# A change to a kernel

A Trainium2 kernel in raw Bass. Each change is traced through the code before it is run; then its result is given, and at the end why.

## The inputs

From the reference program:

~~~python
kernel_name = 'mk_hybrid_d1_jaxref_r4_739cc8'
~~~

The reference program's inputs, by name, type and shape:

~~~text
L0_attn_a_x: float32 [8, 512, 256]
L0_attn_a_attn_W: float32 [256, 512]
L0_attn_a_attn_b: float32 [512]
L0_attn_a_freq_W: float32 [512, 64]
L0_attn_a_freq_b: float32 [64]
L0_attn_a_out_W: float32 [128, 256]
L0_attn_a_out_b: float32 [256]
L0_attn_a_proj_W: float32 [256, 256]
L0_attn_a_proj_b: float32 [256]
L0_attn_a_identity: float32 [256]
L0_attn_b_Wq: float32 [256, 256]
L0_attn_b_Wk: float32 [256, 256]
L0_attn_b_Wv: float32 [256, 256]
L0_attn_b_Wo: float32 [256, 256]
L0_attn_b_gamma: float32 [16]
L0_attn_b_beta: float32 [16]
L0_ffn_Wg: float32 [256, 1024]
L0_ffn_bg: float32 [1024]
L0_ffn_Wu: float32 [256, 1024]
L0_ffn_bu: float32 [1024]
L0_ffn_Wd: float32 [1024, 256]
L0_ffn_bd: float32 [256]
L0_ffn_Wq: float32 [256, 512]
L0_ffn_keys: float32 [4, 64, 2, 64]
L0_ffn_down_embed: float32 [1024, 256]
L0_ffn_up_embed: float32 [1024, 256]
~~~

## The kernel

This version passes the check below. Parts that the changes do not touch are left out, as marked.

~~~python
from contextlib import ExitStack
import math
import concourse.bass as bass
from concourse import mybir
F32 = mybir.dt.float32
F32R = mybir.dt.float32r
BF16 = mybir.dt.bfloat16
U16 = mybir.dt.uint16
I16 = mybir.dt.int16
I32 = mybir.dt.int32
ACT = mybir.ActivationFunctionType
ALU = mybir.AluOpType
AX = mybir.AxisListType
P = 128
B, T, C = 8, 512, 256
KC = C // P
TJ = T // P
NF = 64
SHIFTS = [1 << s for s in range(9)]
# ... lines 20 to 33 left out
for _name, _n in (("v", C), ("z", C), ("proj", C), ("bd", C), ("f", P), ("gq", P), ("gz", P), ("id", P)):
# ... lines 35 to 41 left out
class ScanSignals:
    def __init__(self, sem, tag):
        self.all = [sem(f"{tag}_{n}") for n in (
# ... lines 45 to 52 left out
class FfnSignals:
    def __init__(self, sem, tag):
        self.all = [sem(f"{tag}_{n}") for n in (
# ... lines 56 to 64 left out
class AttnSignals:
    def __init__(self, sem, tag):
        self.all = [sem(f"{tag}_{n}") for n in (
# ... lines 68 to 77 left out
def spread(ap, axis, n):
    out = ap.unsqueeze(axis)
    shape = list(out.shape)
    shape[axis] = n
    return out.to_broadcast(shape)
def setup(nc, w, io, sem):
    with ExitStack() as ctx:
        def tmp(name, shape, dt=F32):
            return ctx.enter_context(nc.sbuf_tensor(name, shape, dt))
        bank = [ctx.enter_context(nc.psum_tensor(f"setup_bank{i}", [P, 512], F32)) for i in range(4)]
# ... lines 88 to 158 left out
        for half in range(2):
            fw = [freqw[:, 2 * half + k, :] for k in range(KC)]
            cols = slice(half * NF, (half + 1) * NF)
            jobs.append(([(outwT[:, k, :], fw[k]) for k in range(KC)], P, w.gz[:, cols], 1.0 / TURN))
# ... lines 163 to 165 left out
            for name, col in (("gz", bo_col), ("gq", bq_col)):
                at = BIAS[name][0] + half * NF
                jobs.append(([(col[:, k:k + 1], fw[k]) for k in range(KC)], 1, brow[0:1, at:at + NF], 1.0 / TURN))
            if half == 0:
# ... lines 170 to 173 left out
        for q in range(2):
            for h in range(H):
                rows = slice(q * NKEYS, (q + 1) * NKEYS)
# ... lines 177 to 181 left out
        with nc.Block() as block:
            @block.sync
            def _(sp):
# ... lines 185 to 206 left out
            def _(pool):
# ... lines 208 to 212 left out
                pool.memset(w.first_ones[:, 0:T], 1.0)
                pool.memset(w.first_ones[:, T:2 * T], 0.0).then_inc(bias_cleared, 1)
                pool.wait_ge(bias_cleared, 2)
                pool.memset(w.first_ones[0:3, T:2 * T], 1.0)
# ... lines 217 to 226 left out
                pool.tensor_copy(w.identb[:], w.ident[:])
# ... lines 228 to 242 left out
            def _(pe):
                pe.wait_ge(loaded, 16 * len(loads))
                pe.wait_ge(ident_ready, 1)
                for n, (products, m, dst, scale) in enumerate(jobs):
                    if n >= 4:
                        pe.wait_ge(job_out, n - 3)
                    width = products[0][1].shape[-1] if products[0][1] is not None else P
                    out = bank[n % 4][0:m, 0:width]
                    if products[0][1] is None:
# ... lines 252 to 260 left out
            def _(act):
                act.wait_ge(steps, 4 + 2 * H)
                act.activation(w.selb[:], w.sel[:], ACT.Copy)
# ... lines 264 to 267 left out
            def _(dve):
# ... lines 269 to 277 left out
                    dve.wait_ge(chain, at + 4)
                    dve.tensor_copy(parts[0:1, 2, cols], b).then_inc(chain, 1)
                f0 = BIAS["f"][0]
                dve.wait_ge(rows_loaded, 16 * len(bias_rows))
                dve.tensor_scalar(brow[0:1, f0:f0 + NF], fq_row[:], 1.0 / TURN, None, ALU.mult).then_inc(chain, 1)
                dve.tensor_scalar(brow[0:1, f0 + NF:f0 + 2 * NF], fq_row[:], 1.0 / TURN, 0.25,
                                  ALU.mult, ALU.add).then_inc(chain, 1)
                dve.wait_ge(chain, 2)
                split_biases(slice(0, NGIVEN), 0)
                for n, (products, m, dst, scale) in enumerate(jobs):
                    width = products[0][1].shape[-1] if products[0][1] is not None else P
                    dve.wait_ge(job_done, n + 1)
                    src = bank[n % 4][0:m, 0:width]
                    if len(dst.shape) == 4:
                        src = src.rearrange("p (i q l) -> p i q l", q=LQ, l=NHI)
                    if scale == 1.0:
                        dve.tensor_copy(dst, src).then_inc(job_out, 1)
                    else:
                        dve.tensor_scalar(dst, src, scale, None, ALU.mult).then_inc(job_out, 1)
                dve.wait_ge(job_out, len(jobs))
                split_biases(slice(NGIVEN, NBIAS), 1)
def add_bias(pe, w, out, name, g, times=1):
    a, b = BIAS[name]
    rows = slice(32 * g, 32 * g + 32)
    parts = spread(w.bias3[rows, a:b], 1, times) if times > 1 else w.bias3[rows, a:b]
    return pe.matmul(out, w.ones3[rows, :], parts, start=True, stop=True)
def scan_attention(nc, w, sem):
    with ExitStack() as ctx:
        def tmp(name, shape, dt=F32):
            return [ctx.enter_context(nc.sbuf_tensor(f"{name}{lane}", shape, dt)) for lane in range(2)]
        def psum(name, n):
            return [ctx.enter_context(nc.psum_tensor(f"{name}{lane}", [P, n], F32)) for lane in range(2)]
        zb, gb, fb = psum("zb", 4 * C), psum("gb", 4 * P), psum("fb", T)
        stats, mv, rstd = tmp("a_stats", [P, TJ, 6]), tmp("a_mv", [P, TJ, 2]), tmp("a_rstd", [P, TJ])
        xn = tmp("a_xn", [P, TJ, C])
        y = tmp("a_y", [P, TJ, C])
        xT = tmp("a_xT", [P, KC, T])
        v = tmp("a_v", [P, TJ, C])
        gs = tmp("a_gs", [P, 2 * TJ, 2, NF])
        whole, turns, wave = tmp("a_whole", [P, T]), tmp("a_turns", [P, T]), tmp("a_wave", [P, T])
        pause, idle = tmp("a_pause", [P, 1]), tmp("a_idle", [P, 1])
        peak, scale = tmp("a_peak", [P, TJ]), tmp("a_scale", [P, TJ, 2])
        S = w.scan_signals
        NS = len(SHIFTS)
        ROUNDS = B // 2
        def twice(g):
            return spread(g[:].rearrange("p (q n) -> p q n", n=NF), 2, 2)
        def nth(i, per_lane, k, lane):
            return i * (2 * per_lane) + 2 * k + lane + 1
        def halves(i, s, lane, half):
            return i * (4 * (NS + 1)) + 4 * s + 2 * lane + half + 1
        with nc.Block() as block:
            @block.vector
            def _(dve):
                for b in range(B):
                    dve.wait_ge(w.x_loaded[b], 16)
                def moments(r):
                    for l in range(2):
                        for j in range(TJ):
                            dve.bn_stats(stats[l][:, j, :], w.x[:, bass.ds(r * 2 * TJ + l * TJ + j, 1), :]
                                         ).then_inc(S.stats_ready, 1)
                        dve.wait_ge(S.stats_ready, r * (2 * TJ) + (l + 1) * TJ + START)
                        dve.memset(pause[l][:], 0.0)
                        for j in range(TJ):
                            dve.bn_aggr(mv[l][:, j, :], stats[l][:, j, :]).then_inc(S.mv_ready, 1)
                def normalise(r):
                    for l in range(2):
                        dve.wait_ge(S.rstd_ready, nth(r, 1, 0, l) + START)
                        for j in range(TJ):
                            dve.tensor_scalar(xn[l][:, j, :], w.x[:, bass.ds(r * 2 * TJ + l * TJ + j, 1), :],
                                              mv[l][:, j, 0:1], rstd[l][:, j:j + 1],
                                              ALU.subtract, ALU.mult).then_inc(S.xn_ready, 1)
                def a_round(i, last):
                    for l in range(2):
                        dve.wait_ge(S.z_psum, halves(i, 0, l, 1) + START)
                        dve.tensor_copy(gs[l][:], twice(gb[l])).then_inc(S.gs_ready, 1)
                    for s in range(NS):
                        for l in range(2):
                            dve.wait_ge(S.whole_ready, nth(i, NS, s, l) + START)
                            dve.scalar_tensor_tensor(out=turns[l][:], in0=whole[l][:], scalar=MAGIC, in1=fb[l][:],
# ... lines 358 to 364 stand in the diff
                            dve.wait_ge(S.peak_ready, i * (4 * NS) + 4 * s + 2 * l + 2 + START)
                            dve.tensor_scalar(peak[l][:], peak[l][:], 1e-6, None, ALU.add).then_inc(S.peak_eps, 1)
                            dve.wait_ge(S.peak_eps, nth(i, NS, s, l) + START)
                            dve.reciprocal(scale[l][:], spread(peak[l][:], 2, 2)).then_inc(S.scale_ready, 1)
                            dve.wait_ge(S.scale_ready, nth(i, NS, s, l) + START)
                            if s < NS - 1:
                                by = spread(spread(scale[l][:].rearrange("p j q -> p (j q)"), 2, 2), 3, NF)
                                dve.tensor_tensor(gs[l][:], twice(gb[l]), by, ALU.mult).then_inc(S.gs_ready, 1)
                            else:
                                dve.wait_ge(S.v_ready, nth(i, 1, 0, l) + START)
                                for j in range(TJ):
                                    dve.scalar_tensor_tensor(out=y[l][:, j, :], in0=zb[l][:, j * C:(j + 1) * C],
                                                             scalar=scale[l][:, j, 0:1], in1=v[l][:, j, :],
                                                             op0=ALU.mult, op1=ALU.mult).then_inc(S.y_ready, 1)
                        if not last and s == 2:
                            moments(i + 1)
                        if not last and s == 4:
                            normalise(i + 1)
                    for l in range(2):
                        dve.wait_ge(S.proj_psum, nth(i, 1, 0, l) + START)
                        xs = w.x[:, bass.ds((i * 2 + l) * TJ, TJ), :].rearrange("p j c -> p (j c)")
                        dve.tensor_tensor(xs, zb[l][:], xs, ALU.add).then_inc(S.x_added, 1)
                moments(0)
                normalise(0)
                with dve.Fori(0, ROUNDS - 1) as i:
                    a_round(i, last=False)
                a_round(ROUNDS - 1, last=True)
            @block.gpsimd
            def _(pool):
                with pool.Fori(0, ROUNDS) as i:
                    for l in range(2):
                        pool.wait_ge(S.mv_ready, i * (2 * TJ) + (l + 1) * TJ + START)
                        pool.wait_ge(S.xn_ready, i * (2 * TJ) + START)
                        pool.tensor_tensor(rstd[l][:], mv[l][:, :, 1], w.eps[:, 0:TJ], ALU.add).then_inc(S.var_eps, 1)
                        pool.wait_ge(S.var_eps, nth(i, 1, 0, l) + START)
                        pool.tensor_tensor(rstd[l][:], rstd[l][:], w.minus_half[:, 0:TJ], ALU.pow
                                           ).then_inc(S.rstd_ready, 1)
            @block.tensor
            def _(pe):
                def turn_to(l, src, out):
                    for k in range(KC):
                        for j in range(TJ):
                            mm = pe.transpose(out[:, k * T + j * P:k * T + (j + 1) * P],
                                              src[:, j, k * P:(k + 1) * P], w.ident[:])
                    return mm
                def token_biases(l, bz, bg):
                    for n in range(2):
                        add_bias(pe, w, zb[l][:, n * T:(n + 1) * T], bz, n, 2)
                    if bg is not None:
                        add_bias(pe, w, gb[l][:], bg, 2, TJ)
                def tokens(l, lhsT, rz, rg, done):
                    for j in range(TJ):
                        for out, n, r in ((gb[l], P, rg), (zb[l], C, rz)):
# ... lines 418 to 424 stand in the diff
                    for l in range(2):
                        pe.wait_ge(S.xn_ready, i * (2 * TJ) + (l + 1) * TJ + START)
                        pe.wait_ge(S.x_added, i * 2 + START)
                        turn_to(l, xn[l], zb[l]).then_inc(S.xT_psum, 1)
                    for l in range(2):
                        pe.wait_ge(S.xT_ready, nth(i, 2, 0, l) + START)
                        token_biases(l, "v", "gq")
# ... lines 432 to 437 stand in the diff
                            for j in range(TJ):
                                width = min(P, T - j * P - n)
                                if width > 0:
                                    prev = gs[l][:, 2 * j].rearrange("p d n -> p (d n)")
                                    pe.matmul(fb[l][:, j * P + n:j * P + n + width], prev, w.ident[:, 0:width],
                                              start=False, stop=False, is_transpose=width == P, skip_group_check=True)
                            for j in range(TJ):
                                own = gs[l][:, 2 * j + 1].rearrange("p d n -> p (d n)")
# ... lines 446 to 456 stand in the diff
                        pe.wait_ge(S.y_ready, i * (2 * TJ) + (l + 1) * TJ + START)
                        turn_to(l, y[l], zb[l]).then_inc(S.y_psum, 1)
                    for l in range(2):
                        pe.wait_ge(S.xT_ready, nth(i, 2, 1, l) + START)
                        token_biases(l, "proj", None)
                        tokens(l, [xT[l][:, k, :] for k in range(KC)], [w.wproj[:, k, :] for k in range(KC)],
                               None, None).then_inc(S.proj_psum, 1)
            @block.scalar
            def _(act):
                with act.Fori(0, ROUNDS) as i:
                    act.activation(idle[0][:], w.eps[:, 0:1], ACT.Sin)
                    for l in range(2):
                        act.wait_ge(S.xT_psum, nth(i, 1, 0, l) + START)
                        act.activation(xT[l][:].rearrange("p k t -> p (k t)"), zb[l][:], ACT.Copy).then_inc(S.xT_ready, 1)
                    for l in range(2):
                        act.wait_ge(S.z_psum, halves(i, 0, l, 1) + START)
                        act.activation(v[l][:].rearrange("p j c -> p (j c)"), zb[l][:], ACT.Copy).then_inc(S.v_ready, 1)
                    for s in range(NS):
                        for l in range(2):
                            act.wait_ge(S.f_psum, nth(i, NS, s, l) + START)
                            act.activation(whole[l][:], fb[l][:], ACT.Copy, bias=MAGIC).then_inc(S.whole_ready, 1)
                        for l in range(2):
                            act.wait_ge(S.turns_ready, nth(i, NS, s, l) + START)
                            act.activation(wave[l][:], turns[l][:], ACT.Sin, scale=-SIN_SCALE).then_inc(S.wave_ready, 1)
                    for l in range(2):
                        act.wait_ge(S.y_psum, nth(i, 1, 0, l) + START)
                        act.activation(xT[l][:].rearrange("p k t -> p (k t)"), zb[l][:], ACT.Copy).then_inc(S.xT_ready, 1)
def experts_ffn(nc, w, io, sem, tag):
    with ExitStack() as ctx:
        def tmp(name, shape, dt=F32):
            return ctx.enter_context(nc.sbuf_tensor(f"{tag}_{name}", shape, dt))
        def psum(name, n):
            return ctx.enter_context(nc.psum_tensor(f"{tag}_{name}", [P, n], F32))
        G = TJ * H
        UNITS = 2 * FC
        two, acc = [psum(f"two{n}", 1024) for n in range(3)], psum("acc", TJ * C)
        stats, mv = tmp("stats", [P, TJ, 6]), tmp("mv", [P, TJ, 2])
        rstd, shift = tmp("rstd", [P, TJ]), tmp("shift", [P, TJ])
        xn = tmp("xn", [P, TJ, C])
        hot_x = xn[:].rearrange("p j c -> p (j c)").bitcast(BF16).rearrange("p (g r i) -> p g r i", g=G, i=KPH)
        wgu = [tmp("wg", [P, 2, KC, DCD], F32R), tmp("wu", [P, 2, KC, DCD], F32R)]
        E = tmp("E", [P, 2, H, T])
        mid = tmp("mid", [P, 4, T])
        gate = tmp("gate", [P, 2, T])
        reach = tmp("reach", [P, FC, T])
        hT = tmp("hT", [P, 2, KC, T], F32R)
        sim_row = tmp("sim", [P, TJ * 512])
        sim = sim_row[:].rearrange("p (t q h k) -> p t q h k", q=2, h=H, k=NKEYS)
        scoreT, digitsT = tmp("scoreT", [P, LQ, T]), tmp("digitsT", [P, LQ, T], BF16)
        digits = tmp("digits", [P, LQ, TJ, H, 2 * NHI], BF16)
        over_cols = tmp("over_cols", [P, TJ, 32])
        whole_gu = [mid[:].rearrange("p f t -> p (f t)"), E[:, 1].rearrange("p h t -> p (h t)")]
        mixed = [mid[:, 0, :], mid[:, 1, :]]
        pairs = [gate[:], mid[:, 2:4, :]]
        hot_y = [E[:, 0, 2 * n:2 * n + 2].rearrange("p h t -> p (h t)").bitcast(BF16).rearrange(
            "p (h k j) -> p h k j", h=H, j=KPH) for n in range(2)]
        scores = scoreT[:].rearrange("p q (t h r) -> p q t h r", h=H, r=2 * NHI)
        ranking = digitsT[:].rearrange("p q t -> p (q t)").bitcast(F32).rearrange("p (n g i) -> p n g i", g=G, i=KPH)
        top, below, expo = ranking[:, 0:2], ranking[:, 2:4], ranking[:, 4:6]
        idx = tmp("idx", [P, 2, G, KPH], U16)
        spare = E[:, 1].rearrange("p h t -> p (h t)")
        half_codes = spare[:, 0:512].rearrange("p (h k n) -> p h k n", h=H, n=2)
        cand, marked, weight = (spare[:, 512 * n:512 * n + G * CANDS].rearrange("p (g c) -> p g c", g=G)
                                for n in (1, 2, 3))
        best, row_sum, beyond = ranking[:, 6], ranking[:, 7], tmp("beyond", [P, G, KPH])[:]
        count_code = tmp("count_code", [P, G, KPH], I16)
        total, ln_total, inv_total, offset, over, highest_sum = (tmp(n, [P, G]) for n in (
            "total", "ln_total", "inv_total", "offset", "over", "highest_sum"))
        idle, pause = tmp("idle", [P, 2]), tmp("pause", [P, 16])
        S = w.ffn_signals[tag]
        ROUNDS = B
        RANK_STEPS = 44
        readers = {"x": "both", "m": "act", "r": "act", "g": "both", "d": "both", "s": "act", "z": "dve",
                   "o": "dve", "S": "act", "R": "dve"}
        prepare = [("x", 0), ("m", 0), ("m", 1)]
        dense = [("r", n) for n in range(4)] + [("g", f) for f in range(FC)]
        sparse = [("d", 0), ("s", 0), ("z", 0)] + [(n, 2 * c + p) for c in range(FC) for n in "SR" for p in range(2)]
        sparse.insert(len(sparse) - 1, ("o", 0))
        order = dense + sparse
        each = order + prepare
# ... lines 537 to 551 left out
        with nc.Block() as block:
            @block.sync
            def _(sp):
# ... lines 555 to 558 left out
            def _(dve):
                dve.memset(over_cols[:], 0.0)
                def moments(r, tiles):
                    for j in tiles:
                        dve.bn_stats(stats[:, j, :], w.x[:, bass.ds(r * TJ + j, 1), :]).then_inc(S.stats_ready, 1)
                    dve.wait_ge(S.stats_ready, r * TJ + tiles[-1] + 1 + START)
                    dve.memset(pause[:, 15:16], 0.0)
                    for j in tiles:
# ... lines 567 to 576 left out
                def a_round(i, turns, first, last):
# ... lines 578 to 603 left out
                    def one_hot(t):
                        need(("idx", t))
                        if t >= 2:
                            need(("half", t - 2))
                        lo = idx[:, 1, t * H:(t + 1) * H, ::-1]
                        link(("hot", t), dve.tensor_tensor(hot_y[t % 2], spread(w.iota_lo[:], 1, H),
                                                           spread(lo, 2, NKEYS), ALU.is_equal))
                    def half_code(t):
# ... lines 612 to 615 left out
                        link(("half", t), dve.scalar_tensor_tensor(
                            out=half_codes, in0=words[:, :, :, 2:4], scalar=2.0 ** 64, in1=words[:, :, :, 0:2],
                            op0=ALU.mult, op1=ALU.add))
                    def rank_code(t):
                        need(("half", t))
# ... lines 621 to 625 left out
                    def gated(f):
# ... lines 627 to 629 left out
                        dve.scalar_tensor_tensor(out=mid[:, f % 4, :], in0=wide(turns, ("g", f))[:, T:2 * T],
# ... lines 631 to 649 left out
                    for rect, xs, ys in zip(rects(cand), (top[:, 0, :, 0:2], top[:, 0, :, 2:KPH]),
                                            (top[:, 1], top[:, 1, :, 0:2])):
                        n, m = xs.shape[-1], ys.shape[-1]
                        link(("cand", m), dve.tensor_tensor(rect, spread(xs, 3, m), spread(ys, 2, n), ALU.add))
# ... lines 654 to 666 left out
                    link("hot_x", dve.tensor_tensor(hot_x, spread(w.iota_lo[:, 0:NHI, :], 1, G),
                                                    spread(idx[:, 0], 2, NHI), ALU.is_equal))
# ... lines 669 to 673 left out
                    for rect, out, ys in zip(rects(cand), rects(weight), (expo[:, 1], expo[:, 1, :, 0:2])):
                        link(("weight", ys.shape[-1]), dve.tensor_tensor(out, rect, spread(ys, 2, rect.shape[2]), ALU.mult))
                    with nc.allow_low_precision(reason="whole multiples of 2048 up to 16384"):
                        for rect, rows in zip(rects(cand), (slice(0, 2), slice(2, KPH))):
                            link(("count", rows.start), dve.tensor_reduce(count_code[:, :, rows], rect, AX.X, ALU.add))
                    need(("weight", 2))
                    for rect, rows in zip(rects(weight), (slice(0, 2), slice(2, KPH))):
# ... lines 681 to 684 left out
                    link("hot_count", dve.tensor_tensor(hot_x, hot_x, spread(count_code[:].bitcast(BF16), 2, NHI), ALU.mult))
# ... lines 686 to 704 left out
                    dve.tensor_copy(of_all[:, 1:LQ], spread(of_all[:, 0], 1, LQ - 1)).then_inc(S.digits_ready, 1)
# ... lines 706 to 713 left out
                    for part in (range(0, 1), range(1, LQ)):
                        for q in part:
                            m = dve.tensor_tensor(shifted[:, q].rearrange("p (t h) r -> p t h r", h=H), hi,
                                                  spread(offset[:].rearrange("p (t h) -> p t h", h=H), 3, NHI), ALU.subtract)
# ... lines 718 to 721 left out
                    codes = wide(turns, ("d", 0))[:].bitcast(I16).rearrange("p (q t) -> p q t", t=T)
# ... lines 723 to 740 left out
                    for u in range(UNITS):
# ... lines 742 to 745 left out
                        dve.scalar_tensor_tensor(out=two_heads, in0=wide(turns, ("R", u))[:], scalar=PICKED_ABOVE,
                                                 in1=two_heads, op0=ALU.is_gt, op1=ALU.mult).then_inc(S.dve_read, 1)
                        if u == UNITS - 2:
# ... lines 749 to 751 left out
                            dve.tensor_tensor(last_rows, wide(turns, ("o", 0))[96:P, 0:T], last_rows, ALU.add
# ... lines 753 to 773 left out
            def _(pool):
# ... lines 775 to 794 left out
            def _(pe):
# ... lines 796 to 804 left out
                def turn_x(i, turns, r):
                    pe.wait_ge(S.xn_ready, r * TJ + TJ + START)
                    out = claim(i, turns, ("x", 0))
                    for k in range(KC):
                        for j in range(TJ):
                            mm = pe.transpose(out[:, k * T + j * P:k * T + (j + 1) * P],
# ... lines 811 to 821 left out
                def a_round(i, turns, last):
                    for n in range(4):
                        out = claim(i, turns, ("r", n))
                        for c in (2 * n, 2 * n + 1):
                            mm = three_products(out[:, (c % 2) * T:(c % 2 + 1) * T],
# ... lines 827 to 839 left out
                    for f in range(FC):
                        out = claim(i, turns, ("g", f))
                        for n, weights in enumerate(wgu):
                            mm = three_products(out[:, n * T:(n + 1) * T], lambda a, k: weights[:, a, k, f * P:(f + 1) * P],
# ... lines 844 to 850 left out
                    for q in range(LQ):
                        for t in range(TJ):
                            mm = pe.transpose(out[:, q * T + t * P:q * T + (t + 1) * P],
                                              digits[:, q, t].rearrange("p h r -> p (h r)"), w.identb[:])
                    mm.then_inc(S.filled, 1)
                    for q in range(LQ):
# ... lines 857 to 862 left out
                        for t in range(TJ):
                            at = q % 2 * T + t * P
# ... lines 865 to 874 left out
                    def fill(name, stationary, moving):
# ... lines 876 to 878 left out
                        for h in (u % 2 * 2, u % 2 * 2 + 1):
                            rows = slice(32 * h, 32 * h + 32)
                            mm = pe.matmul(out[:, (h % 2) * T:(h % 2 + 1) * T],
# ... lines 882 to 886 left out
                    for c in range(FC):
# ... lines 888 to 891 left out
                        fill(("R", 2 * c), w.selb, digitsT)
# ... lines 893 to 898 left out
                        fill(("R", 2 * c + 1), w.selb, digitsT)
# ... lines 900 to 917 left out
            def _(act):
# ... lines 919 to 941 left out
                def a_round(i, turns, last):
# ... lines 943 to 947 left out
                    def gates(f):
# ... lines 949 to 951 left out
                        act.activation(gate[:, f % 2, :], wide(turns, ("g", f))[:, 0:T], ACT.Silu, bias=w.bg[:, f:f + 1]
# ... lines 953 to 965 left out
                    codes = wide(turns, ("d", 0))[:].bitcast(I16).rearrange("p (q t) -> p q t", t=T)
# ... lines 967 to 993 left out
        self.before, self.each = before, each
        self.S = S
# ... lines 996 to 1014 left out
        for engine, signal in (("act", self.S.act_read), ("dve", self.S.dve_read)):
# ... lines 1016 to 1024 left out
def linear_attention(nc, w, sem):
    with ExitStack() as ctx:
# ... lines 1027 to 1043 left out
        hT = tmp("hT", [P, KC, T])
# ... lines 1045 to 1050 left out
        qT, kT = tmp("qT", [P, HP, T], F32R), tmp("kT", [P, HP, T], F32R)
        va = tmp("va", [P, TJ, HEADS, VW])
        U = [tmp(f"U{k}", [P, QH, WIDTH[k]]) for k in range(3)]
        y_heads = tmp("y_heads", [P, T])
        den, inv = tmp("den", [P, TJ, QH]), tmp("inv", [P, TJ, QH])
        S = w.attn_signals
# ... lines 1057 to 1068 left out
        def lower_part(engine, r, t, m):
# ... lines 1070 to 1072 left out
            return engine.tensor_tensor(lo, spread(heads, 2, 2), spread(part[:, :, 0, :], 2, 2), ALU.subtract)
        with nc.Block() as block:
            @block.vector
            def _(dve):
# ... lines 1077 to 1092 left out
                def head_deviations(r, p):
# ... lines 1094 to 1107 left out
                    for t in (2 * p, 2 * p + 1):
                        dve.tensor_tensor(qk[:, t], qk[:, t], spread(rms[:, t * NG:(t + 1) * NG], 2, FEAT), ALU.mult
# ... lines 1110 to 1119 left out
                def divide(i, g):
# ... lines 1121 to 1127 left out
                    dve.tensor_tensor(out, y[:, :, :, 0:FEAT], spread(inv[:], 3, FEAT), ALU.mult
                                      ).then_inc(S.y_ready, 1)
                def a_batch(i, turns, last, moments_ahead):
                    if not last:
                        normalise(i + 1)
                    for u in range(UNITS):
                        g, k = u // 3, u % 3
                        dve.wait_ge(*turns.read(i, ("s", 2 * u + 1)))
                        for _, at in BLOCKS[k]:
                            diagonal = U[k][:, :, at:at + P]
                            mask = dve.tensor_tensor(diagonal, diagonal, spread(w.tri[:], 1, QH), ALU.mult)
# ... lines 1139 to 1172 left out
                dve.scalar_tensor_tensor(out=rows, in0=spread(mean[:], 3, FEAT), scalar=-1.0 / FEAT, in1=rows,
# ... lines 1174 to 1190 left out
            def _(pool):
# ... lines 1192 to 1197 left out
                def features(r):
                    for t in range(TJ):
                        pool.wait_ge(S.scaled, r * TJ + t + 1 + START)
                        pool.tensor_tensor(qk[:, t], qk[:, t], spread(w.gamma[:], 1, NG), ALU.mult
                                           ).then_inc(S.gamma_step, 1)
                        pool.wait_ge(S.gamma_step, r * TJ + t + 1 + START)
                        pool.tensor_tensor(qk[:, t], qk[:, t], spread(w.beta[:], 1, NG), ALU.add
# ... lines 1205 to 1214 left out
            def _(pe):
# ... lines 1216 to 1219 left out
                def turn(out):
                    for k in range(KC):
                        for j in range(TJ):
                            mm = pe.transpose(out[:, k * T + j * P:k * T + (j + 1) * P],
# ... lines 1224 to 1248 left out
                def scores(i, turns, n):
# ... lines 1250 to 1255 left out
                    for j in range(2):
                        pair, rows = (QH * g + 2 * q) // 2, slice(64 * j, 64 * j + 64)
                        for b, (kb, at) in enumerate(BLOCKS[k]):
                            mm = pe.matmul(out[:, j * 512 + at:j * 512 + at + T - kb * P],
                                           kT[rows, pair, kb * P:(kb + 1) * P], qT[rows, pair, kb * P:T],
                                           start=(b == 0), stop=True, skip_group_check=(b > 0))
                    mm.then_inc(S.filled, 1)
                def outputs(i, u):
# ... lines 1264 to 1267 left out
                    for kb, at in BLOCKS[k]:
                        for j in range(QH):
                            mm = pe.matmul(yT[32 * j:32 * j + 32, kb * P:T], va[:, kb, QH * g + j, :],
                                           U[k][:, j, at:at + T - kb * P], start=(kb == 0), stop=True,
# ... lines 1272 to 1340 left out
            def _(act):
# ... lines 1342 to 1351 left out
                def upper_part(i, turns, r, n):
# ... lines 1353 to 1359 left out
                    act.activation(hi, spread(heads, 2, 2), ACT.Copy).then_inc(S.hi_ready, 1)
# ... lines 1361 to 1369 left out
                def head_root(r, p):
                    act.wait_ge(S.var_ready, r * TJ + 2 * p + 2 + START)
                    two_tiles = slice(p * 2 * NG, (p + 1) * 2 * NG)
# ... lines 1373 to 1415 left out
def program(nc, io, phases=("a", "f1", "b", "f2")):
    with ExitStack() as ctx:
# ... lines 1418 to 1423 left out
        w.ident, w.identb, w.tri = sb("ident", [P, P]), sb("identb", [P, P], BF16), sb("tri", [P, P])
        w.ones3, w.first_ones = sb("ones3", [ROWS, P], BF16), sb("first_ones", [32, 2 * T], BF16)
        w.minus_half, w.eps = sb("minus_half", [P, 32]), sb("eps", [P, 32])
        w.iota_lo, w.zeros = sb("iota_lo", [P, NKEYS, KPH], U16), sb("zeros", [P, 32])
        w.sel, w.selb = sb("sel", [P, 2, 8, NHI]), sb("selb", [P, 2, 8, NHI], BF16)
# ... lines 1429 to 1440 left out
        with ExitStack() as scan_ctx:
# ... lines 1442 to 1444 left out
            w.wz, w.gz = scan_sb("wz", [P, C]), scan_sb("gz", [P, P])
# ... lines 1446 to 1454 left out
        with nc.Block() as block:
            @block.sync
            def _(sp):
# ... lines 1458 to 1496 left out
def kernel(**inputs):
# ... lines 1498 to 1506 left out
    out = nc.dram_tensor("out_x", (B, T, C), F32, kind="ExternalOutput").ap()
    program(nc, arguments(args, out))
    return _run(nc, [arrays], core_ids=[0]).results[0]["out_x"]
~~~

## The check

Each version is built for the chip and then run in the instruction-level simulator with its race detector on. The run must end, and the outputs must be finite and agree with the reference within bounds. A version can fail by a data race, a semaphore race, a deadlock, NaN or inf, wrong values, a read of memory that it has not written, or a refusal by the build. The simulator fills memory that was never written with NaN and refuses most reads of bytes that still belong to an earlier tile.

## Change 1, to the kernel above

~~~diff
--- before.py
+++ after.py
@@ -358,7 +358,7 @@
                                                      op0=ALU.subtract, op1=ALU.subtract).then_inc(S.turns_ready, 1)
                         for l in range(2):
                             for half in range(2):
-                                tiles = slice(half * TJ // 2, (half + 1) * TJ // 2)
+                                tiles = slice(0, TJ - 1) if half == 0 else slice(TJ - 1, TJ)
                                 dve.wait_ge(S.z_psum, halves(i, s + 1, l, half) + START)
                                 dve.tensor_reduce(peak[l][:, tiles], zb[l][:].rearrange("p (j c) -> p j c", c=C)[:, tiles],
                                                   AX.X, ALU.max, apply_absolute_value=True).then_inc(S.peak_ready, 1)
@@ -418,7 +418,7 @@
                             for k, a in enumerate(lhsT if r is not None else []):
                                 mm = pe.matmul(out[:, j * n:(j + 1) * n], a[:, j * P:(j + 1) * P], r[k],
                                                start=False, stop=k == len(lhsT) - 1, skip_group_check=True)
-                        if done is not None and j % (TJ // 2) == TJ // 2 - 1:
+                        if done is not None and j >= TJ - 2:
                             mm.then_inc(done, 1)
                     return mm
                 with pe.Fori(0, ROUNDS) as i:
@@ -432,6 +432,7 @@
                         tokens(l, [xT[l][:, k, :] for k in range(KC)], [w.wv[:, k, :] for k in range(KC)],
                                [w.gq[:, k, :] for k in range(KC)], S.z_psum)
                     for s, n in enumerate(SHIFTS):
+                        more = s < NS - 1
                         for l in range(2):
                             pe.matmul(fb[l][:], w.freq_bias[:], w.first_ones[:, T - n:2 * T - n], start=True, stop=True)
                             pe.wait_ge(S.gs_ready, nth(i, NS, s, l) + START)
@@ -446,11 +447,13 @@
                                 mm = pe.matmul(fb[l][:, j * P:(j + 1) * P], own, w.ident[:],
                                                start=False, stop=True, is_transpose=True, skip_group_check=True)
                             mm.then_inc(S.f_psum, 1)
+                            if l == 0 and s > 0:
+                                token_biases(l, "z", "gz" if more else None)
                         for l in range(2):
                             if s == 0:
                                 pe.wait_ge(S.v_ready, nth(i, 1, 0, l) + START)
-                            more = s < NS - 1
-                            token_biases(l, "z", "gz" if more else None)
+                            if l == 1 or s == 0:
+                                token_biases(l, "z", "gz" if more else None)
                             pe.wait_ge(S.wave_ready, nth(i, NS, s, l) + START)
                             tokens(l, [wave[l]], [w.wz[:]], [w.gz[:]] if more else None, S.z_psum)
                     for l in range(2):
~~~

### Trace

1. The hunks.
- Hunk 1 (dve): `tiles` becomes 0:3 for half 0 and 3:4 for half 1; it touches `peak[l]`, reads of `zb[l]`, `z_psum`, `peak_ready`.
- Hunk 2 (pe, `tokens`): `done` increments when `j >= TJ - 2`; it touches `z_psum`.
- Hunk 3: `more` is defined at the top of the s loop.
- Hunk 4: for l=0, s>0, `token_biases(0, "z", ...)` moves into the first lane loop, after `mm.then_inc(S.f_psum, 1)`; it writes `zb[0]` and `gb[0]`. Lane 1 and s=0 stay in place.

2. Counts. TJ = 4, NS = 9. Increments came at j=1,3 and now come at j=2,3, still two per `tokens` call. A round has 10 calls × 2 lanes × 2 = 40 = 4·(NS+1), matching `halves`. With START left off, i=0, s=0, l=0 waits for 5 and 6; i=1, s=4, l=1 for 63 and 64; i=3, s=8, l=1 for 159 and 160, the final total. The waits on `halves(i, 0, l, 1)` still mean j=3 is finished. `peak_ready` still gets two increments per lane and step. The proj call passes `done=None`. No count shifts.

3. Coverage and `more`. Tiles 0:3 and 3:4 together fill `peak[l][:, 0:4]` before the `peak_ready` wait. The input is [128,3,256] or [128,1,256] from PSUM, one tensor input on DVE, which is legal. `more` is set before every use: true for s=0..7, false at s=8.

4. Is tile data ready? In `tokens` the inner order is `gb` then `zb`, so `mm` is the `zb` matmul of tile j. The first increment rides on j=2's matmul. The Trainium skill (TensorE: Matmul & The Clock Gate) states that matmuls start and end in program order, so tiles 0..2 are written when half 0's wait passes. By address, the read is covered.

5. Banks. `zb[l]` is [128, 1024] fp32, 4 KiB per partition, two banks of 512 columns. Each lane holds 2+1+1 banks, so the two lanes fill all 8 and `zb` sits on bank boundaries. Tile j covers columns 256j..256j+255: tiles 0,1 are in the first bank, tiles 2,3 in the second. The old split at j=1 followed that boundary.

Does half 0's reduce now share a bank with a running matmul? Take i=0, s=0, l=0. DVE passes `dve.wait_ge(S.z_psum, halves(i, s + 1, l, half) + START)` at 5, after j=2, and reads columns 0..767. Columns 512..767 lie in the second bank. PE continues with j=3: `gb[0][:, 384:512]`, then `zb[0][:, 768:1024]`, second bank, all 128 partitions. No wait precedes these matmuls inside `tokens`, and DVE waits for 6 only before half 1. The Trainium skill (PSUM — Partial Sum Buffer) states that a TensorE write and a VectorE read on one bank and quadrant collide even at disjoint columns, and that guarding must go by bank. The pair is unordered. It recurs for both lanes at every s: value 63 for i=1, s=4, l=1, and 159 on the last trip, where `rg` is None and the `zb` matmul follows directly.

6. The moved biases against readers of `zb[0]`. At step s≥1 they follow `pe.wait_ge(S.gs_ready, nth(i, NS, s, l) + START)`. For i=0, s=1, l=0 that value is 3. DVE increments 1 and 2 with the opening copies, and 3 with `dve.tensor_tensor(gs[l][:], twice(gb[l]), by, ALU.mult)` for step 0, lane 0. That instruction stands behind the `peak_ready`, `peak_eps` and `scale_ready` waits, so both reduces of `zb[0]` are complete, and it is itself the reader of `gb[0]`. For s=8 the value is 17, from step 7, lane 0. ACT's copy into `v[0]` was awaited at s=0 through `v_ready`. The overwrite is ordered behind every reader.

7. The moved biases and written-bits. `add_bias` uses `start=True` on the two `zb[0]` banks and the `gb[0]` bank. Between it and `tokens(0, ...)`, PE runs lane 1's matmuls into `fb[1]`, another bank, so its `start=True` leaves those bits set and `start=False` accumulates. The preceding neighbour writes `fb[0]`, also a separate bank. The operands `w.ones3` and `w.bias3` are constants; where `bias3` is written is left out. No wait was removed, and each lane gets exactly one bias call per step.

8. Weighing. Counts, coverage and the moved biases hold. The one fault is step 5: DVE's three-tile reduce reads the second bank of `zb[l]` while PE's j=3 matmul is free to write it, first at i=0, s=0, l=0. The lack of ordering is structural. The doubt is whether the detector works by bank or only by byte, as the columns are disjoint. The forecast is a data race as a PSUM bank conflict.

Verdict before the run: it fails with a data race (chance of passing: 17 in 100).

### Result

The version failed with a data race.

~~~text
PsumBankConflict: PSUM bank conflict (core 0): DVE READ(zb0) and the earlier PE WRITE(zb0) both use PSUM bank 1, partitions 0-31, and nothing orders them: the earlier instruction is PE instruction #171 and engine DVE is only synchronized with PE instructions through #169.
Prior Instruction I-1592 :  PE Matmult out=[dt.float32@zb0_set+768:[[1024, 128], [1, 256]]] in=[dt.float32@wz_set:[[256, 128], [1, 256]], dt.float32@a_wave0_set+384:[[512, 128], [1, 128]]] start_tensor_calc=False stop_tensor_calc=True tile_size=(128, 128) tile_position=(0, 0)  update:S[a_z_psum]++1
Current Instruction I-707 : DVE TensorReduce wait:S[a_z_psum]>=R[DVE_tmp_704] out=[dt.float32@a_peak0_set:[[4, 128], [1, 3]]] in=[dt.float32@zb0_set:[[1024, 128], [256, 3], [1, 256]]] op=AluOpType.max axis=AxisListType.X apply_absolute_value=True  update:S[a_peak_ready]++1
~~~

## Trying a fix

Step 5 found it: PE #171 is tile 3's matmul at `zb0` column 768, #169 tile 2's, whose increment releases DVE's three-tile reduce into bank 1. That reduce must await tile 3; moving its wait keeps the 3/1 split, where restoring `tiles` would undo it.

~~~diff
--- before.py
+++ after.py
@@ -360,5 +360,5 @@
                             for half in range(2):
                                 tiles = slice(0, TJ - 1) if half == 0 else slice(TJ - 1, TJ)
-                                dve.wait_ge(S.z_psum, halves(i, s + 1, l, half) + START)
+                                dve.wait_ge(S.z_psum, halves(i, s + 1, l, 1) + START)
                                 dve.tensor_reduce(peak[l][:, tiles], zb[l][:].rearrange("p (j c) -> p j c", c=C)[:, tiles],
                                                   AX.X, ALU.max, apply_absolute_value=True).then_inc(S.peak_ready, 1)
~~~

Both reduces now wait for tile 3's increment, 6 at i=0, s=0, l=0 and 160 at the end, so every `zb[l]` write of the call precedes them. PE needs nothing from DVE inside `tokens`, so no deadlock arises, and no count changes. The remaining risk is the hoisted biases, never reached before; `gs_ready` puts them behind the readers of `zb[0]` and `gb[0]`, and lane 1's `fb[1]` is another bank. Passing is likely. Chance of passing: 92 in 100.

The patched version passed the check.

The run confirms the patch in the simulator; it was not run on a chip. It cures the fault by ordering the first reduce behind tile 3's `zb` write. The 3/1 split stays, but gives up its overlap with that tile, and the increment after tile 2 now releases no reduce by itself. "never reached before" is likely only, since the message names no round or step. The hoisted biases passed along with it, not tested alone.

## Why change 1 failed

The Trainium skill (PSUM — Partial Sum Buffer) states that two engines on one bank and quadrant collide even at disjoint columns, so guarding goes by bank. Before the change, increments at j=1 and j=3 and two-tile slices kept each reduce in a bank that PE had finished. By that page a chip would raise `PSUM_COLLISION` and the reader could get wrong data whenever the two overlap (not run).

The trace in hindsight. Step 5 decided it, and it holds: it found no wait between half 0's reduce and the write to `zb[0][:, 768:1024]`. The result settles step 8's doubt: between two engines in PSUM the detector works by bank and quadrant, not only by byte. The message names lane 0 but no round or step, so "first at i=0, s=0, l=0" is likely only. The patched version keeps the moved `token_biases`, which agrees with steps 6 and 7 in the simulator only. Step 7 rested on left-out lines for the writer of `bias3`.

To carry over. When a change moves a semaphore increment within a run of matmuls into one PSUM tensor, or changes the slice read after it, convert the columns to banks of 512 fp32 and check that the early read shares no bank and quadrant with a matmul that nothing orders before or after that read.
